# A change to a kernel

A Trainium2 kernel in raw Bass. Each change is traced through the code before it is run; then its result is given, and at the end why.

## The inputs

From the reference program:

~~~python
kernel_name = 'mk_gnn_resnorm_d1_gnn_r8_d41a4d'
_drawn_inputs = setup_inputs
def setup_inputs(seed: int=0):
    np.random.seed(seed)
    _w = jnp.asarray
    def _rec_inputs():
        import jax
        import jax.numpy as jnp
        _gk = jax.random.key(seed)
        x = -0.0001978 + 0.9998 * jax.random.normal(jax.random.fold_in(_gk, 1), (12500, 64), jnp.float32)
        _s = jax.random.randint(jax.random.fold_in(_gk, 2), (100000,), 0, 12500, jnp.int32)
        _d = jax.random.randint(jax.random.fold_in(_gk, 3), (100000,), 0, 12500, jnp.int32)
        _loop = jnp.arange(12500, dtype=jnp.int32)
        src = jnp.concatenate([_s, _d, _loop])
        dst = jnp.concatenate([_d, _s, _loop])
        _o = jnp.argsort(dst, stable=True)
        src = src[_o]
        dst = dst[_o]
        edge_attr_64 = 5.93493e-05 + 1.00006 * jax.random.normal(jax.random.fold_in(_gk, 11), (212500, 64), jnp.float32)
        return (x, src, dst, edge_attr_64)
    x, src, dst, edge_attr_64 = _rec_inputs()
    def _L0_gnn_setup():
        import jax, jax.numpy as jnp
        import numpy as np
        N = 12500
        E = 150000
        D = 64
        def leaky_relu(x, slope=0.2):
            return jnp.where(x >= 0, x, slope * x)
        key = jax.random.key(seed)
        ks = jax.random.split(key, 10)
        indices = jax.random.randint(ks[0], (2, E), 0, N, dtype=jnp.int64)
        features = jax.random.normal(ks[1], (N, D), dtype=jnp.float32)
        e_r = jax.random.normal(ks[2], (E, D), dtype=jnp.float32)
        s = 1.0 / np.sqrt(D)
        W1_w = jax.random.normal(ks[3], (D, D), dtype=jnp.float32) * s
        W1_b = jax.random.normal(ks[4], (D,), dtype=jnp.float32) * s
        W2_w = jax.random.normal(ks[5], (D, D), dtype=jnp.float32) * s
        W2_b = jax.random.normal(ks[6], (D,), dtype=jnp.float32) * s
        Watt_w = jax.random.normal(ks[7], (D, D), dtype=jnp.float32) * s
        Watt_b = jax.random.normal(ks[8], (D,), dtype=jnp.float32) * s
        return {'indices': indices, 'features': features, 'e_r': e_r, 'num_nodes': N, 'W1_w': W1_w, 'W1_b': W1_b, 'W2_w': W2_w, 'W2_b': W2_b, 'Watt_w': Watt_w, 'Watt_b': Watt_b}
    _L0_gnn_all = _L0_gnn_setup()
    _L0_gnn_in = {k: v for k, v in _L0_gnn_all.items() if k in ('W1_w', 'W1_b', 'W2_w', 'W2_b', 'Watt_w', 'Watt_b')}
    del _L0_gnn_all
    return {'x': x, 'src': src, 'dst': dst, 'edge_attr_64': edge_attr_64, 'L0_gnn_W1_w': _L0_gnn_in['W1_w'], 'L0_gnn_W1_b': _L0_gnn_in['W1_b'], 'L0_gnn_W2_w': _L0_gnn_in['W2_w'], 'L0_gnn_W2_b': _L0_gnn_in['W2_b'], 'L0_gnn_Watt_w': _L0_gnn_in['Watt_w'], 'L0_gnn_Watt_b': _L0_gnn_in['Watt_b']}
def setup_inputs(seed=0):
    import zlib
    import numpy as np
    out = dict(_drawn_inputs(seed))
    spreads = {}
    factors = {'L0_gnn_Watt_b': 4.767}
    for name, (base, spread) in spreads.items():
        noise = np.random.default_rng([zlib.crc32(name.encode()), seed]).standard_normal(out[name].shape)
        drawn = base * np.exp(spread * noise) if base else spread * noise
        out[name] = jnp.asarray(drawn.astype(out[name].dtype))
    for name, factor in factors.items():
        out[name] = (out[name] * factor).astype(out[name].dtype)
    return out
~~~

## The kernel

This version passes the check below. Parts that the changes do not touch are left out, as marked.

~~~python
from collections import namedtuple
from contextlib import ExitStack
import concourse.bass as bass
from concourse import mybir
ALU = mybir.AluOpType
ACT = mybir.ActivationFunctionType
AX = mybir.AxisListType
F32 = mybir.dt.float32
BF16 = mybir.dt.bfloat16
I32 = mybir.dt.int32
P = 128
TILES = 15
CHUNK = 4
BUFS = 4
SEARCH_ROW = 1700
STEP = 8
PIECES = 4
MASKED = float(2 ** 100)
FAR = MASKED
LOWEST = -3.0e38
SLOPE = 0.2
EPS_ALPHA = 1e-9
EPS_NORM = 1e-5
Block = namedtuple("Block", "n four two fours twos known")
def at_block(turn, k):
    return Block(turn * BUFS + k, k % BUFS, k % 2, turn + k // BUFS, turn * 2 + k // 2, isinstance(turn, int))
def gnn_layer(nc, x, src, dst, edge_attr, w1, b1, w2, b2, watt, batt, out):
    N, D = x.shape
    E, = src.shape
    BLOCKS = (N + P - 1) // P
    LAST = BLOCKS - 1
    LAST_NODES = N - LAST * P
    W = TILES * P
    WINDOWS = (E + W - 1) // W
    FINAL = WINDOWS - 1
    ROWS = E // SEARCH_ROW
    CHUNKS = [range(a, min(a + CHUNK, TILES)) for a in range(0, TILES, CHUNK)]
    NC = len(CHUNKS)
    PIECE_CHUNKS = [range(a, min(a + 2, NC)) for a in range(0, NC, 2)]
    NP = len(PIECE_CHUNKS)
    ROW = 2 * P
    STEPS = [range(a, min(a + STEP, BLOCKS)) for a in range(0, BLOCKS, STEP)]
    EARLY_STEPS = [(w, c) for w in range(2) for c in range(NC)]
    HEAD_STEPS = len(STEPS) + len(EARLY_STEPS)
    CHECK_STEP, FALLS_STEP, BRANCH_STEP = 5, 9, 10
    PIECE = STEP * (len(STEPS) // PIECES)
    TURNS = (FINAL - 2) // BUFS
    EARLY = LAST - 4
    DEVIATED = [(0, EARLY), (EARLY, LAST), (LAST, BLOCKS)]
    POOLED = [(0, EARLY // 2), (EARLY // 2, EARLY)]
    NORMED = [(EARLY, LAST), (LAST, BLOCKS)]
    SCALE = D ** -0.5
    LANES = ROWS
    STATE = D + 2
    assert BLOCKS * P + P >= N + LANES and (BLOCKS - (PIECES - 1) * PIECE) * STATE <= TILES * (2 * D + 1)
    assert D == 64 and ROWS * SEARCH_ROW == E and BLOCKS % 2 == 0 and TURNS * BUFS + 1 < FINAL
    assert (BLOCKS - (PIECES - 1) * PIECE) * D <= TILES * (2 * D + 1) and BUFS == PIECES
    assert BLOCKS <= P and ROWS <= P and W <= E and LAST_NODES > 0 and NP == 2
    with ExitStack() as ctx:
        def sb(name, shape, dt=F32):
            return ctx.enter_context(nc.sbuf_tensor(name, shape, dt))
        def bank(name, dt=F32):
            return ctx.enter_context(nc.psum_tensor(name, [P, 512 * 4 // mybir.dt.size(dt)], dt))
        def sem(name):
            return ctx.enter_context(nc.semaphore(name))
        def by_chunk(name):
            return [sem(f"{name}_{c}") for c in range(NC)]
        def by_piece(name):
            return [sem(f"{name}_{p}") for p in range(NP)]
        table = nc.dram_tensor("table", (N, 2 * D), F32, kind="Internal").ap()
        state = nc.dram_tensor("state", (BLOCKS * P + P, STATE), F32, kind="Internal").ap()
# ... lines 72 to 112 left out
        h3 = [sb(f"h3_{k}", [P, 3, D], BF16) for k in range(2)]
        xw = [sb(f"xw{k}", [P, D]) for k in range(BUFS)]
        sel = [sb(f"sel{k}", [P, 1]) for k in range(BUFS)]
        hot = [sb(f"hot{k}", [P, TILES, P], BF16) for k in range(BUFS)]
# ... lines 117 to 143 left out
        sum_prodT = sb("sum_prodT", [P, P])
        z1 = sb("z1", [P, D])
        z2 = sb("z2", [P, D])
        y_new = sb("y_new", [P, D])
# ... lines 148 to 158 left out
        def by_partition(t):
            return t[0:LAST * P, :].rearrange("(p b) d -> p b d", p=P)
        falling = hotT[0][:, :, :].rearrange("p g n -> p (g n)")[:, 0:SEARCH_ROW - 1]
        taken = [0]
        def part(width, dt=F32):
            taken[0] += width
            view = spare[0:LANES, taken[0] - width:taken[0]]
            return view if dt is F32 else view.bitcast(dt)
        g_src, g_dst, g_to = part(1, I32), part(1, I32), part(1, I32)
        g_edge, g_source, g_target = part(D), part(2 * D), part(2 * D)
# ... lines 169 to 178 left out
        ps_acc = bank("ps_acc")
# ... lines 180 to 223 left out
        h_in = [sem(f"h_in{k}") for k in range(2)]
        xw_in = [sem(f"xw_in{k}") for k in range(BUFS)]
        h_high = sem("h_high")
        h_left_set = sem("h_left_set")
# ... lines 228 to 252 left out
        spT_sb = sem("spT_sb")
        out_ps = sem("out_ps")
        y_done = sem("y_done")
        own = {name: sem(f"dve_{name}") for name in
               ("rel", "base", "score", "fwd", "bwd", "row", "gap", "first", "last",
                "sum", "den", "rden", "z1", "z2", "y", "bn", "aggr", "rstd", "own")}
        g_lower_set, g_fresh = scored[0], scored[1]
        g_in = edge_in[0], row_in[0], row_in[1]
        g_got = gathered[2][0:3]
        g_put = gathered[3][0]
        g_back = edge_in[1]
        g_added, g_tanh_done = added[0], tanh_done[0]
        g_wide, g_wide_ps = runs_done, rows_ps
        g_args, g_exps = arg_done, weights_done[0]
        g_sent_done, g_sums_ps, g_new_done = row_done, back_ps, hot_ps[0]
        g_own = own["rel"]
        std_ready = sem("std_ready")
        rstd_ready = sem("rstd_ready")
        centred = sem("centred")
        normed = sem("normed")
        pool_centred = sem("pool_centred")
        pool_normed = sem("pool_normed")
        stored = sem("stored")
        block = ctx.enter_context(nc.Block())
        def head_shape(s):
            if s < len(STEPS):
                return P, len(STEPS[s]) * D
            return D, len(CHUNKS[EARLY_STEPS[s - len(STEPS)][1]]) * P
        def pipeline(e, step):
            def turn(t, k):
                step(*(at_block(t, k + j) for j in (-3, -2, -1, 0, 1, 2)))
            for k in range(-1, BUFS):
                turn(0, k)
            with e.Fori(1, TURNS) as t:
                for k in range(BUFS):
                    turn(t, k)
            for k in range(TURNS * BUFS, WINDOWS + 3):
                turn(0, k)
        def exists(b):
            return not b.known or 0 <= b.n < WINDOWS
        def carried(b):
            return not b.known or 0 < b.n < FINAL
        def edge_at(b):
            return E - W if b.known and b.n == FINAL else b.n * W
        def follows(b, n):
            return not b.known or b.n >= n
        def cols(c):
            return CHUNKS[c][0], CHUNKS[c][-1] + 1
        def piece(p):
            return CHUNKS[PIECE_CHUNKS[p][0]][0], CHUNKS[PIECE_CHUNKS[p][-1]][-1] + 1
        def expanded(g):
            k = g % (2 * CHUNK)
            return ps_hd[g // (2 * CHUNK)][:, k * D:(k + 1) * D]
        def node_rows(t, b, a, z):
            return t[:, bass.ds(b.n, 1), a:z].rearrange("p a d -> p (a d)")
        def normalise(e, a, z, centred, normed, count):
            y = hx[:, a:z, 0:D]
            e.tensor_tensor(y, y, stats[:, a:z, 0:1].to_broadcast([P, z - a, D]), ALU.subtract).then_inc(centred, 1)
            e.wait_ge(centred, count)
            e.tensor_tensor(y, y, rstd[:, a:z].rearrange("p (b a) -> p b a", a=1).to_broadcast([P, z - a, D]),
                            ALU.mult).then_inc(normed, 1)
        def is_general(e):
            e.wait_ge(windows_ready, 1)
            return e.value_load(general_i[0:1, 0:1], min_val=0, max_val=2 * E) > 0
        def piece_blocks(e, body):
            for k in range(PIECES):
                a, z = k * PIECE, (k + 1) * PIECE if k < PIECES - 1 else BLOCKS
                with e.Fori(0, z - a) as i:
                    body(Block(i + a, 0, 0, 0, 0, False), k, i)
        @block.sync
        def _(sp):
            def load_x(k):
                a, z = k * PIECE, (k + 1) * PIECE if k < PIECES - 1 else LAST
                sp.dma_start(x_piece[k][:, 0:z - a, :], by_partition(x)[:, a:z, :]).then_inc(x_in[k], 16)
            load_x(0)
            sp.wait_ge(consts, 2)
            for k in range(2):
                sp.dma_start(watt2[k * D:(k + 1) * D, k * D:(k + 1) * D], watt).then_inc(watt_in, 16)
            for k in range(1, PIECES):
                load_x(k)
            sp.dma_start(x_piece[PIECES - 1][0:LAST_NODES, LAST - (PIECES - 1) * PIECE, :], x[LAST * P:N, :]).then_inc(x_in[PIECES - 1], 16)
            sp.dma_start(bases_i[:, 0:FINAL], dst[0:FINAL * W].rearrange("(a w c) -> a w c", a=1, c=W)[:, :, 0:1]
                         .rearrange("a w c -> a (w c)"), allow_slow_non_contiguous=True).then_inc(bases_in, 16)
            for k, e in ((WINDOWS, FINAL * W), (WINDOWS + 1, E - W)):
                sp.dma_start(bases_i[:, k:k + 1], dst[e:e + 1].rearrange("(a e) -> a e", a=1)).then_inc(bases_in, 16)
            sp.dma_start(w12[:, 0, :], w1).then_inc(w12_in, 16)
# ... lines 339 to 342 left out
            def load_indices(b):
                o = edge_at(b)
                for tile, vector in ((src_i[b.four], src), (dst_i[b.four], dst)):
                    sp.dma_start(tile[:, :], vector[bass.ds(o, W)].rearrange("(p g) -> p g", g=TILES))\
                        .then_inc(index_in[b.four], 16)
            sp.wait_ge(old_set, 1)
            sp.dma_start(out[N - P:N, :], y_old[:, :]).then_inc(stored, 16)
# ... lines 350 to 356 left out
            def base_at(b):
                return sp.value_load(base_i[0:1, b.n:b.n + 1] if b.known else base_i[0:1, bass.ds(b.n, 1)],
                                     min_val=0, max_val=N - P)
            def load_edges(b):
                sp.dma_start(edge[b.two][:, :, :],
                             edge_attr[bass.ds(edge_at(b), W), :].rearrange("(p g) d -> p g d", g=TILES))\
                    .then_inc(edge_in[b.two], 16)
            def load_row(b):
                o = edge_at(b)
                if b.known and b.n == 0:
                    sp.dma_start(row_i[0][:, 2:ROW].rearrange("a (p e) -> a p e", e=2),
                                 dst[TILES - 1:P * TILES - 1].rearrange("(a p g) -> a p g", a=1, g=TILES)[:, :, 0:2],
                                 allow_slow_non_contiguous=True).then_inc(row_in[0], 16)
                    sp.dma_start(row_i[0][:, 1:ROW + 1:ROW - 1],
                                 dst[0:2 * (W - 1)].rearrange("(a e c) -> a e c", a=1, c=W - 1)[:, :, 0:1]
                                 .rearrange("a e c -> a (e c)"),
                                 allow_slow_non_contiguous=True).then_inc(row_in[0], 16)
                    return
                sp.dma_start(row_i[b.two][:, 0:ROW].rearrange("a (p e) -> a p e", e=2),
                             dst[bass.ds(o - 1, W)].rearrange("(a p g) -> a p g", a=1, g=TILES)[:, :, 0:2],
# ... lines 377 to 379 left out
            def load_h(b, n):
                sp.dma_start(hw[b.two][:, :], table[bass.ds(n, P), 0:D]).then_inc(h_in[b.two], 16)
            def load_nodes(b, n):
                sp.dma_start(xw[b.four][:, :], x[bass.ds(n, P), :]).then_inc(xw_in[b.four], 16)
            def store_nodes(b, n):
                sp.wait_ge(stored, 16 * (b.n + 1))
                sp.wait_ge(y_done, b.n + 1)
                sp.dma_start(out[bass.ds(n, P), :], y_out[b.two][:, :]).then_inc(stored, 16)
                if b.known and b.n == FINAL - 1:
                    sp.wait_ge(stored, 16 * (FINAL + 1))
                    sp.dma_start(y_old[:, :], out[N - P:N, :]).then_inc(old_in, 16)
            def step(third, before, prev, b, nxt, ahead):
                stores_at = base_at(third) if exists(third) else None
                nodes_at = base_at(b) if exists(b) else None
                h_at = base_at(ahead) if exists(ahead) and follows(ahead, 2) else None
                if exists(nxt):
                    if follows(nxt, 2):
# ... lines 397 to 399 left out
                if exists(b):
# ... lines 401 to 407 left out
                    load_nodes(b, nodes_at)
                if exists(ahead) and follows(ahead, 2):
                    sp.wait_ge(consts, 5)
                    sp.wait_ge(h_left_set, ahead.n - 1)
                    load_indices(ahead)
                    load_h(ahead, h_at)
                if exists(third):
                    store_nodes(third, stores_at)
            def general_tile(t):
                sp.wait_ge(g_put, (t + 1) * 16)
                sp.dma_start(g_edge, edge_attr.rearrange("(p c) d -> p c d", p=LANES)[:, bass.ds(t, 1), :]
                             .rearrange("p c d -> p (c d)")).then_inc(g_in[0], 16)
                for k, tile, vector in ((1, g_src, src), (2, g_dst, dst)):
                    sp.dma_start(tile, vector.rearrange("(p c) -> p c", p=LANES)[:, bass.ds(t, 1)],
                                 allow_slow_non_contiguous=True).then_inc(g_in[k], 16)
# ... lines 423 to 431 left out
                def store(a, z):
                    sp.dma_start(by_partition(out)[:, a:z, :], hx[:, a:z, 0:D])\
                        .then_inc(stored, 16)
# ... lines 435 to 450 left out
        def _(pool):
# ... lines 452 to 458 left out
            for b in (at_block(0, n) for n in range(2)):
                pool.wait_ge(index_in[b.four], 32)
                for c, tiles in enumerate(CHUNKS):
                    for g in tiles:
                        pool.indirect_dma_start(got[b.four][:, g, D:2 * D], None, x,
                                                bass.IndirectOffsetOnAxis(ap=src_i[b.four][:, g:g + 1], axis=0))\
                            .then_inc(gathered[b.four][c], 16)
            pool.wait_ge(consts, 5)
            def gather(third, before, prev, b, nxt, ahead):
                if not exists(b) or not follows(b, 2):
                    return
                freed, loaded = b.n - (BUFS - 1), (b.fours + 1) * 32
                if not b.known:
                    freed, loaded = pool.to_reg(freed), pool.to_reg(loaded)
                    pool.wait_ge(consts, 5)
                pool.wait_ge(index_in[b.four], loaded)
                for c, tiles in enumerate(CHUNKS):
                    if c % 2 == 0 and follows(b, BUFS):
                        pool.wait_ge(consts, 5)
                        pool.wait_ge(summed[c // 2], freed)
                    for g in tiles:
                        pool.indirect_dma_start(got[b.four][:, g, 0:2 * D], None, table,
                                                bass.IndirectOffsetOnAxis(ap=src_i[b.four][:, g:g + 1], axis=0))\
                            .then_inc(gathered[b.four][c], 16)
            def general_tile(t):
                def rows(k, tile, source, index):
                    pool.indirect_dma_start(tile, None, source, bass.IndirectOffsetOnAxis(ap=index, axis=0),
                                            bounds_check=source.shape[0] - 1, oob_is_err=True).then_inc(g_got[k], 16)
                loads, tiles = pool.to_reg((t + 1) * 16), pool.to_reg(t + 1)
                pool.wait_ge(consts, 5)
                pool.wait_ge(g_in[1], loads)
                pool.wait_ge(g_in[2], loads)
                rows(0, g_source, table, g_src)
                rows(1, g_target, table, g_dst)
                rows(2, g_old, state, g_dst)
                pool.wait_ge(consts, 5)
                pool.wait_ge(g_new_done, tiles)
                pool.indirect_dma_start(state, bass.IndirectOffsetOnAxis(ap=g_to, axis=0), g_new, None,
                                        bounds_check=state.shape[0] - 1, oob_is_err=True).then_inc(g_put, 16)
# ... lines 498 to 517 left out
        def _(act):
            def load_indices(b):
                o = edge_at(b)
                for tile, vector in ((src_i[b.four], src), (dst_i[b.four], dst)):
                    act.dma_start(tile[:, :], vector[bass.ds(o, W)].rearrange("(p g) -> p g", g=TILES))\
                        .then_inc(index_in[b.four], 16)
            for n in range(2):
                load_indices(at_block(0, n))
# ... lines 526 to 531 left out
            def copy_xT(s):
                p, n = head_shape(s)
                act.wait_ge(xT_ps, s + 1)
                if s >= 2:
                    act.wait_ge(h_ps, s - 1)
                act.activation(xT[s % 2][0:p, 0:n], ps_hd[s % 2][0:p, 0:n], ACT.Copy).then_inc(xT_sb, 1)
            def place_x(k):
                act.wait_ge(x_in[k], 16 if k < PIECES - 1 else 32)
                a, z = k * PIECE, (k + 1) * PIECE if k < PIECES - 1 else BLOCKS
                act.activation(hx[:, a:z, D:2 * D], x_piece[k][:, :, :], ACT.Copy).then_inc(x_set, 1)
            for s in range(HEAD_STEPS):
                copy_xT(s)
                if s % (PIECE // STEP) == 0 and s // (PIECE // STEP) < PIECES:
                    place_x(s // (PIECE // STEP))
            act.wait_ge(w_ps, 2)
            act.activation(w12T[:, :], ps_misc[:, 0:D], ACT.Copy).then_inc(w_sb, 1)
            def copy_hot(b, p):
                a, z = piece(p)
                act.wait_ge(hot_ps[p], b.n + 1)
                if follows(b, 2):
                    act.wait_ge(hd_ready[p], b.n - 1)
                ps = ps_hot[p][:, 0:(z - a) * P].rearrange("p (g e) -> p g e", e=P)
                if p == NP - 1:
                    if follows(b, BUFS):
                        act.wait_ge(carry_ps, b.n - (BUFS - 1))
                    act.activation(sel[b.four][:, :], ps[:, z - a - 1, P - 1:P], ACT.Copy, bias=1.0, scale=-1.0)
                act.activation(hotT[b.two][:, a:z, :], ps, ACT.Copy, bias=1.0, scale=-1.0).then_inc(hot_sb[p], 1)
            def split_h(b, part):
                if part == 0:
                    act.wait_ge(h_in[b.two], (b.twos + 1) * 16)
                    if follows(b, 2):
                        act.wait_ge(hd_ready[NP - 1], b.n - 1)
                    act.activation(h3[b.two][:, 0, :], hw[b.two][:, :], ACT.Copy, scale=SCALE).then_inc(h_high, 1)
                else:
                    act.wait_ge(h_left_set, b.n + 1)
                    act.activation(h3[b.two][:, 1, :], h_left[:, :], ACT.Copy).then_inc(h_mid, 1)
            def tanh(b, c):
                a, z = cols(c)
                act.wait_ge(added[c], b.n + 1)
                act.activation(edge[b.two][:, a:z, :], edge[b.two][:, a:z, :], ACT.Tanh).then_inc(tanh_done[c], 1)
            def set_ids(b):
                act.wait_ge(index_in[b.four], (b.fours + 1) * 32)
                if follows(b, 1):
                    act.wait_ge(arg_done, b.n)
                ids = dst_i[b.four][:, 0:TILES]
                act.activation(here[:, :], ids, ACT.Copy, scale=FAR)
                act.activation(away[:, :], ids, ACT.Copy, scale=-FAR).then_inc(here_set, 1)
                act.wait_ge(here_set, b.n + 1)
                act.activation(from_first[:, :], ids, ACT.Identity, bias=here[:, 0:1], scale=-FAR)
                act.activation(from_last[:, :], ids, ACT.Identity, bias=away[:, TILES - 1:TILES], scale=FAR)
                act.wait_ge(row_in[b.two], (b.twos + 1) * 32)
                act.activation(row_here[:, :], row_i[b.two][:, :], ACT.Copy, scale=FAR).then_inc(ids_set, 1)
            def weigh(b, p):
                if p == 0:
                    act.wait_ge(arg_done, b.n + 1)
                if follows(b, 1):
                    act.wait_ge(summed[p], b.n)
                if p == 0 and carried(b):
                    if follows(b, 2):
                        act.wait_ge(summed[NP - 1], b.n)
                    act.activation(carry_weight[:, :], carry_arg[:, :], ACT.Exp)
                for g in range(*piece(p)):
                    last = act.activation(weight[:, g, :], hot[b.four][:, g, :], ACT.Exp,
                                          bias=arg[:, g:g + 1], scale=-MASKED)
                last.then_inc(weights_done[p], 1)
            def copy_sum_prod(b):
                act.wait_ge(spT_ps, b.n + 1)
                act.activation(sum_prodT[:, :], m_spT, ACT.Copy).then_inc(spT_sb, 1)
            def deviation(b):
                act.wait_ge(own["aggr"], b.n + 1)
                act.activation(std1[:, :], mean_var[:, 1:2], ACT.Sqrt, bias=eps_col[:, 0:1]).then_inc(std_set, 1)
            def copy_carry(b):
                act.wait_ge(carry_ps, b.n + 1)
                act.activation(carry_row[:, :], m_carry, ACT.Copy).then_inc(carry_sb, 1)
            def deviations(k):
                a, z = DEVIATED[k]
                act.wait_ge(y_done, z)
                act.activation(std[:, a:z], stats[:, a:z, 1], ACT.Sqrt, bias=eps_col[:, 0:1]).then_inc(std_ready, 1)
            def step(third, before, prev, b, nxt, ahead):
                if exists(b):
                    tanh(b, 0)
                    tanh(b, 1)
                if exists(nxt):
                    split_h(nxt, 0)
                    copy_hot(nxt, 0)
                if exists(prev):
                    weigh(prev, 0)
                if exists(b):
                    tanh(b, 2)
                if exists(nxt):
                    split_h(nxt, 1)
                    copy_hot(nxt, 1)
                if exists(prev):
                    weigh(prev, 1)
                if exists(before):
                    copy_sum_prod(before)
                if exists(prev) and carried(prev):
                    copy_carry(before)
                if exists(third):
                    deviation(third)
                if exists(b):
                    tanh(b, 3)
                    set_ids(b)
            def general_tile(t):
                act.wait_ge(g_added, t + 1)
                act.activation(g_edge, g_edge, ACT.Tanh).then_inc(g_tanh_done, 1)
                act.wait_ge(g_args, t + 1)
                act.activation(g_prob, g_arg, ACT.Exp)
                act.activation(g_keep, g_fade, ACT.Exp).then_inc(g_exps, 1)
            with act.If(is_general(act)):
                with act.Fori(0, E // LANES) as t:
                    general_tile(t)
                piece_blocks(act, lambda b, k, i: copy_sum_prod(b))
                for k in range(len(DEVIATED)):
                    deviations(k)
            with act.Else():
                pipeline(act, step)
        @block.tensor
        def _(pe):
            pe.wait_ge(consts, 5)
            pe.wait_ge(watt_in, 32)
            pe.transpose(ps_misc[:, 0:P], watt2[:, :], ident[:, :]).then_inc(w_ps, 1)
            def transpose_x(s):
                if s % (PIECE // STEP) == 0 and s // (PIECE // STEP) < PIECES:
                    k = s // (PIECE // STEP)
                    pe.wait_ge(x_in[k], 16 if k < PIECES - 1 else 32)
                if s >= 2:
                    pe.wait_ge(xT_sb, s - 1)
                for k in range(0, len(STEPS[s]), 2):
                    b = STEPS[s][k]
                    p = min(b // PIECE, PIECES - 1)
                    last = pe.transpose(ps_hd[s % 2][:, k * D:(k + 2) * D],
                                        x_piece[p][:, b - p * PIECE:b - p * PIECE + 2, :].rearrange("p b d -> p (b d)"),
                                        ident[:, :])
                last.then_inc(xT_ps, 1)
            def transpose_early(s):
                w, c = EARLY_STEPS[s - len(STEPS)]
                pe.wait_ge(gathered[w][c], 16 * len(CHUNKS[c]))
                pe.wait_ge(xT_sb, s - 1)
                for k, g in enumerate(CHUNKS[c]):
                    last = pe.transpose(ps_hd[s % 2][0:D, k * P:(k + 1) * P], got[w][:, g, D:2 * D], ident[:, :])
                last.then_inc(xT_ps, 1)
# ... lines 674 to 705 left out
            def transpose_hot(b, p):
                pe.wait_ge(hot_built[PIECE_CHUNKS[p][-1]], b.n + 1)
                if follows(b, 1):
                    pe.wait_ge(hot_sb[p], b.n)
                for g in range(*piece(p)):
                    k = g - piece(p)[0]
                    last = pe.transpose(ps_hot[p][:, k * P:(k + 1) * P],
                                        hot[b.four][:, g, :], ident16[:, :])
                last.then_inc(hot_ps[p], 1)
            def expand(b, p):
                pe.wait_ge(hot_sb[p], b.n + 1)
                if p == 0:
                    pe.wait_ge(h_mid, b.n + 1)
                    pe.wait_ge(h_low, b.n + 1)
                if follows(b, 1):
                    pe.wait_ge(scored[PIECE_CHUNKS[p][-1]], b.n)
                for g in range(*piece(p)):
                    for part in range(3):
                        last = pe.matmul(expanded(g), hotT[b.two][:, g, :], h3[b.two][:, part, :],
                                         start=(part == 0), stop=(part == 2))
                last.then_inc(hd_ready[p], 1)
            def lay_rows(b):
                pe.wait_ge(consts, 5)
                pe.wait_ge(runs_done, b.n + 1)
                if follows(b, 1):
                    pe.wait_ge(row_done, b.n)
                for k in range(2):
                    last = pe.transpose(ps_row[0:1, k:ROW:2], part_max[:, k * (TILES - 1):k * (TILES - 1) + 1],
                                        ident[:, :])
                last.then_inc(rows_ps, 1)
            def lay_back(b):
                pe.wait_ge(consts, 5)
                pe.wait_ge(row_done, b.n + 1)
                if follows(b, 1):
                    pe.wait_ge(arg_done, b.n)
                for k in range(2):
                    last = pe.transpose(m_back[:, k:k + 1], row_max[b.two][0:1, k:ROW:2], ident[0:1, 0:1])
                last.then_inc(back_ps, 1)
            def sum_edges(b, p):
                if p == 0:
                    if follows(b, 1):
                        pe.wait_ge(own["sum"], b.n)
                    if follows(b, 2):
                        pe.wait_ge(own["z1"], b.n - 1)
                pe.wait_ge(weights_done[p], b.n + 1)
                for g in range(*piece(p)):
                    if g == TILES - 1 and carried(b):
                        pe.wait_ge(consts, 5)
                        pe.wait_ge(carry_sb, b.n)
                        pe.matmul(a_sum[0:1, :], carry_weight[:, :], carry_row[:, :], start=False, stop=False)
                    last = pe.matmul(a_sum, weight[:, g, :], got[b.four][:, g, D:2 * D + 1],
                                     start=(g == 0), stop=(g == TILES - 1))
                last.then_inc(summed[p], 1)
            def take_carry(b):
                pe.wait_ge(own["sum"], b.n + 1)
                pe.matmul(m_carry, sel[b.four][:, :], sums[:, :], start=True, stop=True).then_inc(carry_ps, 1)
            def transpose_sum_prod(b):
                pe.wait_ge(sp_done, b.n + 1)
                pe.transpose(m_spT, sum_prod[:, :], ident[:, :]).then_inc(spT_ps, 1)
            def dense(b):
                pe.wait_ge(spT_sb, b.n + 1)
                pe.matmul(a_out, sum_prodT[:, :], w12T[:, :], start=True, stop=True).then_inc(out_ps, 1)
            pe.wait_ge(ones_set, BUFS)
            pe.wait_ge(w_sb, 2)
            pe.wait_ge(numbers_set, 1)
            pe.wait_ge(h_sb, HEAD_STEPS)
            pe.transpose(row_iota, numbers, ident16[:, :]).then_inc(iota_ps, 1)
            def step(third, before, prev, b, nxt, ahead):
                if exists(third):
                    dense(third)
                if exists(b):
                    expand(b, 0)
                if exists(prev):
                    lay_rows(prev)
                if exists(b):
                    expand(b, 1)
                if exists(prev):
                    lay_back(prev)
                if exists(nxt):
                    transpose_hot(nxt, 0)
                    transpose_hot(nxt, 1)
                if exists(prev):
                    sum_edges(prev, 0)
                if exists(before):
                    transpose_sum_prod(before)
                if exists(prev) and carried(prev):
                    take_carry(before)
                if exists(prev):
                    sum_edges(prev, 1)
            def general_tile(t):
                pe.wait_ge(g_wide, t + 1)
                pe.transpose(ps_hd[0][0:LANES, 0:LANES], g_dst_wide, ident[0:LANES, 0:LANES])
                pe.transpose(ps_hd[1][0:LANES, 0:LANES], g_score_wide, ident[0:LANES, 0:LANES])\
                    .then_inc(g_wide_ps, 1)
                pe.wait_ge(g_sent_done, t + 1)
                pe.matmul(ps_sc[0][0:LANES, 0:D + 1], g_same, g_sent, start=True, stop=True).then_inc(g_sums_ps, 1)
            def general_block(b, k, i):
                pe.matmul(a_sum, ident[:, :], state_piece[k][:, bass.ds(i, 1), 0:D + 1].rearrange("p a d -> p (a d)"),
                          start=True, stop=True).then_inc(summed[NP - 1], 1)
                transpose_sum_prod(b)
                dense(b)
                pe.wait_ge(own["z1"], b.n + 1)
            with pe.If(is_general(pe)):
                with pe.Fori(0, E // LANES) as t:
# ... lines 810 to 815 left out
        def _(dve):
            done = [0]
            def link(ins):
                done[0] += 1
                ins.then_inc(dve_c, 1)
                dve.wait_ge(dve_c, done[0])
# ... lines 822 to 849 left out
            def check_bases():
                dve.wait_ge(bases_in, 48)
                link(dve.tensor_copy(bases[:, 0:FINAL], bases_i[:, 0:FINAL]))
                dve.memset(bases[:, 0:1], 0.0)
                dve.memset(bases[:, FINAL:WINDOWS], float(N - P))
                link(dve.tensor_copy(bases[:, WINDOWS:WINDOWS + 2], bases_i[:, WINDOWS:WINDOWS + 2]))
                dve.tensor_copy(base_i[:, :], bases[:, 0:WINDOWS]).then_inc(bases_ready, 1)
                last, edges, final = (bases[:, k:k + 1] for k in (FINAL - 1, WINDOWS + 1, WINDOWS))
                dve.tensor_tensor(rise[:, 0:FINAL - 1], bases[:, 1:FINAL], bases[:, 0:FINAL - 1], ALU.subtract)
                link(dve.tensor_tensor(rise[:, FINAL - 1:FINAL], final, last, ALU.subtract))
                dve.tensor_scalar(wrong[:, 0:FINAL], rise[:, 0:FINAL], float(P - 1), None, ALU.is_gt)
                dve.tensor_scalar(wrong[:, FINAL:FINAL + 1], final, float(N - P), None, ALU.is_lt)
                dve.tensor_scalar(wrong[:, FINAL + 1:FINAL + 2], last, float(N - P), None, ALU.is_gt)
                link(dve.tensor_tensor(wrong[:, FINAL + 2:FINAL + 3], edges, final, ALU.is_ge))
                link(dve.tensor_reduce(over[:, :], wrong[:, 0:FINAL + 3], AX.X, ALU.add))
            def choose():
                dve.wait_ge(head_ps, 1)
                link(dve.tensor_tensor(general[:, :], over[:, :], a_falls, ALU.add))
                dve.tensor_copy(general_i[:, :], general[:, :])
                link(dve.tensor_copy(base_all[:, :], a_bases))
                link(dve.tensor_scalar(valid[:, :], number[:, :], float(N - P), base_all[:, WINDOWS:WINDOWS + 1],
                                       ALU.add, ALU.is_ge))
                dve.tensor_scalar(invalid[:, :], valid[:, :], -1.0, 1.0, ALU.mult, ALU.add).then_inc(windows_ready, 1)
            def step_h(s):
                a, z = STEPS[s][0], STEPS[s][-1] + 1
                dve.wait_ge(h_ps, s + 1)
                dve.tensor_tensor(hx[:, a:z, 0:D], ps_sc[s % 2][:, 0:(z - a) * D].rearrange("p (b d) -> p b d", d=D),
                                  batt_bc[:, :].rearrange("p (a d) -> p a d", a=1).to_broadcast([P, z - a, D]),
                                  ALU.add).then_inc(h_sb, 1)
            def step_early(s):
                w, c = EARLY_STEPS[s - len(STEPS)]
                a, z = cols(c)
                dve.wait_ge(h_ps, s + 1)
                dve.tensor_tensor(got[w][:, a:z, 0:D], ps_sc[s % 2][:, 0:(z - a) * D].rearrange("p (b d) -> p b d", d=D),
                                  batt_bc[:, :].rearrange("p (a d) -> p a d", a=1).to_broadcast([P, z - a, D]),
                                  ALU.add).then_inc(h_sb, 1)
# ... lines 886 to 901 left out
            def chain(name, ins, b):
                ins.then_inc(own[name], 1)
                dve.wait_ge(own[name], b.n + 1)
            def place(b):
                dve.wait_ge(index_in[b.four], (b.fours + 1) * 32)
                if follows(b, 1):
                    dve.wait_ge(hot_built[NC - 1], b.n)
                column = base_all[:, b.n:b.n + 1] if b.known else base_all[:, bass.ds(b.n, 1)]
                chain("base", dve.tensor_copy(base[:, :], column), b)
                chain("rel", dve.tensor_scalar(
                    dst_rel[:, :, :], dst_i[b.four][:, :].rearrange("p (g a) -> p g a", a=1).to_broadcast([P, TILES, 2]),
                    base[:, 0:1], None, ALU.subtract), b)
            def split_h(b, part):
# ... lines 915 to 926 left out
            def build_hot(b, c):
                a, z = cols(c)
                if c == 0 and follows(b, BUFS):
                    dve.wait_ge(weights_done[NP - 1], b.n - (BUFS - 1))
                dve.tensor_tensor(
                    hot[b.four][:, a:z, :].rearrange("p g (n a) -> p g n a", a=2),
                    row_iota.rearrange("p (z n a) -> p z n a", z=1, a=2).to_broadcast([P, z - a, P // 2, 2]),
                    dst_rel[:, a:z, :].rearrange("p g (z a) -> p g z a", z=1).to_broadcast([P, z - a, P // 2, 2]),
                    ALU.not_equal).then_inc(hot_built[c], 1)
            def add(b, c):
                a, z = cols(c)
                if c == 0:
                    dve.wait_ge(edge_in[b.two], (b.twos + 1) * 16)
                dve.wait_ge(gathered[b.four][c], (b.fours + 1) * (16 * (z - a)))
                dve.tensor_tensor(edge[b.two][:, a:z, :], edge[b.two][:, a:z, :], got[b.four][:, a:z, 0:D],
                                  ALU.add).then_inc(added[c], 1)
            def dot(b, c):
                a, z = cols(c)
                dve.wait_ge(consts, 5)
                dve.wait_ge(tanh_done[c], b.n + 1)
                dve.wait_ge(hd_ready[c // 2], b.n + 1)
                for k, g in enumerate(CHUNKS[c]):
                    last = dve.tensor_tensor_reduce(
                        out=edge[b.two][:, g, :], in0=edge[b.two][:, g, :],
                        in1=expanded(g), scale=1.0, scalar=0.0,
                        op0=ALU.mult, op1=ALU.add, accum_out=raw[b.two][:, g:g + 1])
                last.then_inc(scored[c], 1)
            def finish_scores(b):
                dve.wait_ge(scored[NC - 1], b.n + 1)
                chain("score", dve.scalar_tensor_tensor(out=score[:, :], in0=raw[b.two][:, :], scalar=SLOPE,
                                                        in1=raw[b.two][:, :], op0=ALU.mult, op1=ALU.max), b)
                chain("fwd", dve.tensor_tensor_scan(run_max[:, :], gap[:, 0:TILES], score[:, 0:TILES], LOWEST,
                                                    ALU.add, ALU.max), b)
                ends = TILES - 1
                dve.tensor_tensor_scan(part_max[:, ends::-1], gap[:, TILES:0:-1], run_max[:, ends::-1], LOWEST,
                                       ALU.add, ALU.max).then_inc(runs_done, 1)
            def scan_row(b):
                dve.wait_ge(rows_ps, b.n + 1)
                initial = row_max[1 - b.two][:, ROW - 1:ROW] if carried(b) else LOWEST
                chain("row", dve.tensor_tensor_scan(ps_row[0:1, 0:ROW], row_gap[:, 0:ROW], ps_row[0:1, 0:ROW], initial,
                                                    ALU.add, ALU.max), b)
                dve.tensor_tensor_scan(row_max[b.two][:, ROW - 1::-1], row_gap[:, ROW:0:-1], ps_row[0:1, ROW - 1::-1],
                                       LOWEST, ALU.add, ALU.max).then_inc(row_done, 1)
            def exponents(b):
                dve.wait_ge(back_ps, b.n + 1)
                chain("first", dve.scalar_tensor_tensor(out=first_max[:, :], in0=from_first[:, :], scalar=m_back[:, 0:1],
                                                        in1=part_max[:, :], op0=ALU.add, op1=ALU.max), b)
                chain("last", dve.scalar_tensor_tensor(out=edge_max[:, :], in0=from_last[:, :], scalar=m_back[:, 1:2],
                                                       in1=first_max[:, :], op0=ALU.add, op1=ALU.max), b)
                if carried(b):
                    dve.scalar_tensor_tensor(out=carry_arg[:, :], in0=row_max[1 - b.two][:, ROW - 1:ROW],
                                             scalar=row_gap[:, 0:1], in1=row_max[b.two][:, 0:1],
                                             op0=ALU.add, op1=ALU.subtract)
                dve.tensor_tensor(arg[:, 0:TILES], score[:, 0:TILES], edge_max[:, :], ALU.subtract).then_inc(arg_done, 1)
            def set_gaps(b):
                dve.wait_ge(ids_set, b.n + 1)
                dve.wait_ge(arg_done, b.n)
                dve.tensor_tensor(gap[:, 1:TILES], here[:, 0:TILES - 1], here[:, 1:TILES], ALU.subtract)
                chain("gap", dve.tensor_tensor(row_gap[:, 0:ROW], row_here[:, 0:ROW], row_here[:, 1:ROW + 1],
                                               ALU.subtract), b)
            def neighbours(b, xb):
                dve.wait_ge(summed[NP - 1], b.n + 1)
                chain("sum", dve.tensor_copy(sums[:, :], a_sum), b)
                chain("den", dve.tensor_scalar(den[:, :], sums[:, D:D + 1], EPS_ALPHA, None, ALU.add), b)
                chain("rden", dve.reciprocal(rden[:, :], den[:, :]), b)
                dve.tensor_scalar(h_neigh[:, :], sums[:, 0:D], rden[:, 0:1], None, ALU.mult)\
                    .then_inc(h_neigh_done, 1)
                dve.wait_ge(h_neigh_done, b.n + 1)
                dve.tensor_tensor(sum_prod[:, 0:D], h_neigh[:, :], xb, ALU.add)
                dve.tensor_tensor(sum_prod[:, D:2 * D], h_neigh[:, :], xb, ALU.mult).then_inc(sp_done, 1)
            def activated(b):
                dve.wait_ge(own["z1"], b.n + 1)
                chain("z2", dve.scalar_tensor_tensor(out=z2[:, :], in0=z1[:, :], scalar=SLOPE, in1=z1[:, :],
                                                     op0=ALU.mult, op1=ALU.max), b)
            def add_bias(b):
                dve.wait_ge(out_ps, b.n + 1)
                dve.tensor_tensor(z1[:, :], a_out, b12[:, :], ALU.add).then_inc(own["z1"], 1)
            def moments(b):
                dve.bn_stats(bn6[:, :], y_new[:, :]).then_inc(own["bn"], 1)
                dve.wait_ge(consts, 5)
                dve.wait_ge(own["bn"], b.n + 1)
                chain("aggr", dve.bn_aggr(mean_var[:, :], bn6[:, :]), b)
            def finish_nodes(b):
                activated(b)
                chain("y", dve.tensor_tensor(y_new[:, :], xw[b.four][:, :], z2[:, :], ALU.add), b)
                moments(b)
            def normalise_nodes(b):
                dve.wait_ge(std_set, b.n + 1)
                chain("rstd", dve.reciprocal(rstd1[:, :], std1[:, :]), b)
                if b.known and b.n == FINAL:
                    chain("own", dve.tensor_scalar(y_own[:, :], y_new[:, :], mean_var[:, 0:1], rstd1[:, 0:1],
                                                   ALU.subtract, ALU.mult), Block(0, 0, 0, 0, 0, True))
                    chain("own", dve.tensor_scalar(y_own[:, :], y_own[:, :], valid[:, 0:1], None, ALU.mult),
                          Block(1, 0, 0, 0, 0, True))
                    dve.wait_ge(old_in, 16)
                    dve.scalar_tensor_tensor(out=y_out[b.two][:, :], in0=y_old[:, :], scalar=invalid[:, 0:1],
                                             in1=y_own[:, :], op0=ALU.mult, op1=ALU.add).then_inc(y_done, 1)
                    return
                if follows(b, 2):
                    dve.wait_ge(consts, 5)
                    dve.wait_ge(stored, 16 * b.n)
                dve.tensor_scalar(y_out[b.two][:, :], y_new[:, :], mean_var[:, 0:1], rstd1[:, 0:1],
                                  ALU.subtract, ALU.mult).then_inc(y_done, 1)
            def invert(k):
                a, z = DEVIATED[k]
                dve.wait_ge(std_ready, k + 1)
                dve.reciprocal(rstd[:, a:z], std[:, a:z]).then_inc(rstd_ready, 1)
            def normalise_part(k):
                invert(k + 1)
                dve.wait_ge(rstd_ready, k + 2)
                normalise(dve, *NORMED[k], centred, normed, k + 1)
            def step(third, before, prev, b, nxt, ahead):
                if exists(prev):
                    finish_scores(prev)
                if exists(b):
                    add(b, 0)
                if exists(prev):
                    scan_row(prev)
                if exists(nxt):
                    place(nxt)
                    build_hot(nxt, 0)
                    build_hot(nxt, 1)
                if exists(b):
                    add(b, 1)
                    dot(b, 0)
                if exists(nxt):
                    build_hot(nxt, 2)
                    build_hot(nxt, 3)
                if exists(prev):
                    exponents(prev)
                if exists(third):
                    add_bias(third)
                if exists(nxt):
                    split_h(nxt, 0)
                if exists(third):
                    finish_nodes(third)
                if exists(b):
                    add(b, 2)
                    dot(b, 1)
                if exists(before):
                    dve.wait_ge(xw_in[before.four], (before.fours + 1) * 16)
                    neighbours(before, xw[before.four][:, :])
                if exists(nxt):
                    split_h(nxt, 1)
                if exists(b):
                    add(b, 3)
                    dot(b, 2)
                if exists(third):
                    normalise_nodes(third)
                if exists(b):
                    dot(b, 3)
                    set_gaps(b)
            LINKS = 19
            def general_tile(t):
                links = [0]
                def own_next(ins):
                    links[0] += 1
                    ins.then_inc(g_own, 1)
                    dve.wait_ge(g_own, t * LINKS + links[0])
                dve.wait_ge(g_in[2], (t + 1) * 16)
                own_next(dve.tensor_copy(g_dst_f, g_dst))
                own_next(dve.tensor_copy(g_dst_wide, g_dst_f.to_broadcast([LANES, LANES])))
                dve.wait_ge(g_in[0], (t + 1) * 16)
                for k in range(3):
                    dve.wait_ge(g_got[k], (t + 1) * 16)
                dve.tensor_tensor(g_edge, g_edge, g_source[:, 0:D], ALU.add).then_inc(g_added, 1)
                dve.wait_ge(g_tanh_done, t + 1)
                own_next(dve.tensor_tensor(g_edge, g_edge, g_target[:, 0:D], ALU.mult))
                own_next(dve.tensor_reduce(g_raw, g_edge, AX.X, ALU.add))
                own_next(dve.tensor_scalar(g_scaled, g_raw, SCALE, None, ALU.mult))
                own_next(dve.scalar_tensor_tensor(out=g_score, in0=g_scaled, scalar=SLOPE, in1=g_scaled,
                                                  op0=ALU.mult, op1=ALU.max))
                dve.tensor_copy(g_score_wide, g_score.to_broadcast([LANES, LANES])).then_inc(g_wide, 1)
                dve.wait_ge(g_wide_ps, t + 1)
                own_next(dve.tensor_scalar(g_same, ps_hd[0][0:LANES, 0:LANES], g_dst_f, None, ALU.is_equal))
                own_next(dve.tensor_scalar(g_far, ps_hd[0][0:LANES, 0:LANES], g_dst_f, -MASKED,
                                           ALU.not_equal, ALU.mult))
                own_next(dve.tensor_tensor(g_far, g_far, ps_hd[1][0:LANES, 0:LANES], ALU.add))
                own_next(dve.tensor_reduce(g_most, g_far, AX.X, ALU.max))
                own_next(dve.tensor_tensor(g_new[:, D + 1:D + 2], g_most, g_old[:, D + 1:D + 2], ALU.max))
                own_next(dve.tensor_tensor(g_arg, g_score, g_new[:, D + 1:D + 2], ALU.subtract))
                dve.tensor_tensor(g_fade, g_old[:, D + 1:D + 2], g_new[:, D + 1:D + 2], ALU.subtract)\
                    .then_inc(g_args, 1)
                own_next(dve.tensor_tensor(g_before, g_same, g_lower, ALU.mult))
                own_next(dve.tensor_reduce(g_earlier, g_before, AX.X, ALU.max))
                own_next(dve.tensor_tensor(g_rise, g_slot, g_dst_f, ALU.subtract))
                own_next(dve.tensor_tensor(g_move, g_rise, g_earlier, ALU.mult))
                own_next(dve.tensor_tensor(g_scaled, g_dst_f, g_move, ALU.add))
                own_next(dve.tensor_copy(g_to, g_scaled))
                dve.wait_ge(g_exps, t + 1)
                dve.tensor_copy(g_sent[:, D:D + 1], g_prob)
                dve.tensor_scalar(g_sent[:, 0:D], g_source[:, D:2 * D], g_prob, None, ALU.mult)\
                    .then_inc(g_sent_done, 1)
                own_next(dve.tensor_scalar(g_new[:, 0:D + 1], g_old[:, 0:D + 1], g_keep, None, ALU.mult))
                dve.wait_ge(g_sums_ps, t + 1)
                dve.tensor_tensor(g_new[:, 0:D + 1], g_new[:, 0:D + 1], ps_sc[0][0:LANES, 0:D + 1], ALU.add)\
                    .then_inc(g_new_done, 1)
                assert links[0] == LINKS, links
            def general_block(b, k, i):
                neighbours(b, node_rows(hx, b, D, 2 * D))
                add_bias(b)
                activated(b)
                chain("y", dve.tensor_tensor(y_new[:, :], node_rows(hx, b, D, 2 * D), z2[:, :], ALU.add), b)
                dve.tensor_copy(node_rows(hx, b, 0, D), y_new[:, :])
                moments(b)
                dve.tensor_copy(node_rows(stats, b, 0, 2), mean_var[:, :]).then_inc(y_done, 1)
# ... lines 1133 to 1145 left out
_INS = ['x', 'src', 'dst', 'edge_attr_64', 'L0_gnn_W1_w', 'L0_gnn_W1_b', 'L0_gnn_W2_w', 'L0_gnn_W2_b',
        'L0_gnn_Watt_w', 'L0_gnn_Watt_b']
def kernel(**inputs):
# ... lines 1149 to 1153 left out
    for name in _INS:
        a = _np.ascontiguousarray(inputs[name])
        arrays[f"in_{name}"] = a
        args.append(nc.dram_tensor(f"in_{name}", a.shape, mybir.dt.from_np(a.dtype), kind="ExternalInput").ap())
    args.append(nc.dram_tensor("out_0", arrays["in_x"].shape, F32, kind="ExternalOutput").ap())
    gnn_layer(nc, *args)
    r = _run(nc, [arrays], core_ids=[0])
    return r.results[0]["out_0"]
~~~

## The check

Each version is built for the chip and then run in the instruction-level simulator with its race detector on. The run must end, and the outputs must be finite and agree with the reference within bounds. A version can fail by a data race, a semaphore race, a deadlock, NaN or inf, wrong values, a read of memory that it has not written, or a refusal by the build. The simulator fills memory that was never written with NaN and refuses most reads of bytes that still belong to an earlier tile. The race detector takes semaphore waits and drains, with what follows from them, as order. Queue order serves between TensorE's matmuls and transposes, except in the row-tile case below; on another engine it does not order a compute instruction's write after an earlier compute instruction's read, whatever the distance. It also counts as data races, when nothing orders them, two engines on one PSUM bank and 32-partition quadrant, reads included; two matmuls from different row tiles of one tiling mode into one bank and quadrant; and two Pool instructions in which different Q7 cores both read or both write the same 16 partitions, the cores being counted from each operand's start partition. A wait on an engine's compute instruction covers its earlier compute instructions. Most reads of SBUF or PSUM bytes last written under another tensor's name are refused, padding included.

## Change 1, to the kernel above

~~~diff
--- before.py
+++ after.py
@@ -294,6 +294,8 @@
             return not b.known or 0 < b.n < FINAL
         def edge_at(b):
             return E - W if b.known and b.n == FINAL else b.n * W
+        def final(b):
+            return b.known and b.n == FINAL
         def follows(b, n):
             return not b.known or b.n >= n
         def cols(c):
@@ -623,13 +625,16 @@
                     copy_hot(nxt, 1)
                 if exists(prev):
                     weigh(prev, 1)
+                if final(b):
+                    set_ids(b)
+                    tanh(b, 3)
                 if exists(before):
                     copy_sum_prod(before)
                 if exists(prev) and carried(prev):
                     copy_carry(before)
                 if exists(third):
                     deviation(third)
-                if exists(b):
+                if exists(b) and not final(b):
                     tanh(b, 3)
                     set_ids(b)
             def general_tile(t):
@@ -1054,6 +1059,10 @@
                     build_hot(nxt, 3)
                 if exists(prev):
                     exponents(prev)
+                if final(before):
+                    dve.wait_ge(out_ps, third.n + 1)
+                    dve.wait_ge(xw_in[before.four], (before.fours + 1) * 16)
+                    neighbours(before, xw[before.four][:, :])
                 if exists(third):
                     add_bias(third)
                 if exists(nxt):
@@ -1063,7 +1072,7 @@
                 if exists(b):
                     add(b, 2)
                     dot(b, 1)
-                if exists(before):
+                if exists(before) and not final(before):
                     dve.wait_ge(xw_in[before.four], (before.fours + 1) * 16)
                     neighbours(before, xw[before.four][:, :])
                 if exists(nxt):
@@ -1071,11 +1080,13 @@
                 if exists(b):
                     add(b, 3)
                     dot(b, 2)
-                if exists(third):
+                if exists(third) and not final(b):
                     normalise_nodes(third)
                 if exists(b):
                     dot(b, 3)
                     set_gaps(b)
+                if exists(third) and final(b):
+                    normalise_nodes(third)
             LINKS = 19
             def general_tile(t):
                 links = [0]
~~~

### Trace

1. The diff, hunk by hunk.
 - Hunk 1 adds `final(b)`, which is `b.known and b.n == FINAL`. It touches indices only.
 - Hunk 2 (ScalarE `step`): when b is the final window, `set_ids(b)` then `tanh(b, 3)` run ahead of `copy_sum_prod`, `copy_carry` and `deviation`. It touches `here`, `away`, `from_first`, `from_last`, `row_here`, `edge`, `ids_set`, `tanh_done[3]`.
 - Hunk 3 (VectorE `step`): when `before` is the final window, a wait on `out_ps` and `neighbours(before)` move ahead of `add_bias(third)`. It touches `a_sum`, `sums`, `den`, `rden`, `h_neigh`, `sum_prod`, `sp_done`, with `a_out` and `z1` behind them.
 - Hunk 4 suppresses the old place of that `neighbours`.
 - Hunk 5 moves `normalise_nodes(third)` behind `dot(b, 3)` and `set_gaps(b)` when b is final. It touches `y_new`, `mean_var`, `std1`, `rstd1`, `y_out`.

2. Numbers. E = 212500 and W = 1920, so WINDOWS = 111, FINAL = 110 and TURNS = 108 // 4 = 27. The python tail runs `turn(0, k)` for k = 108..113. Inside `Fori`, `known` is False, so `final` returns False before it compares a register. In the first trips (k = -1..3) n is never 110. A middle trip is therefore unchanged. Hunks 2 and 5 act at k = 110 (third 107, before 108, prev 109), and hunks 3 and 4 act at k = 112 (third 109, before 110).

3. Can hunk 2 deadlock at k = 110? ScalarE now runs weigh(109,1), set_ids(110), tanh(110,3), copy_sum_prod(108), copy_carry(108), deviation(107). `set_ids` waits `arg_done` >= 110, raised by exponents(109), which VectorE reaches before add(110,2). `tanh(110,3)` waits `added[3]` >= 111. Before add(110,3), VectorE waits for `out_ps` >= 108 (dense(107), fed by step 109), for `tanh_done[1]`, for `summed[1]` >= 109 from TensorE step 109, and for `tanh_done[2]` at most afterwards. None of these comes from the three ScalarE calls now behind `tanh(110,3)`. TensorE's sum_edges(109,1) does wait `carry_sb` >= 109, but VectorE waits for it only at k = 111. No cycle closes.

4. Do the earlier writes of `set_ids(110)` overwrite live data? `here` and `row_here` were read by set_gaps(109), and `from_first` and `from_last` by exponents(109). `act.wait_ge(arg_done, b.n)` at 110 covers all of these, since a wait on an engine's compute instruction covers its earlier compute instructions. ScalarE's own reads in set_ids(109) come under the same wait, because set_gaps(109) had waited `ids_set` >= 110. The load of `row_i[0]` is awaited with `row_in` >= 56 * 32 = 1792. Part of the SP `step` that issues it is left out, and nothing printed ties it to the moved calls.

5. Hunk 5: is `normalise_nodes(107)` still ordered with its neighbours? It waits `std_set` >= 108 from deviation(107), which ScalarE reaches after tanh(110,3). VectorE has issued add(110,3) by then. The next writer of `y_new` is finish_nodes(108) at k = 111. On VectorE a write after a read needs a wait. finish_scores(110) supplies `chain("score", ...)`, whose instruction is issued after the normalise and whose semaphore is awaited before `y_new` and `mean_var` are rewritten. `y_out[1]` is guarded by `stored` >= 16 * 107, which store_nodes(105) supplies. SP's store_nodes(107) waits `y_done` >= 108, and this is only later, not lost.

6. Hunk 3, progress. At k = 112 the new wait is `out_ps` >= 110. TensorE's dense(109) waits `spT_sb` >= 110, from copy_sum_prod(109) at k = 111. That follows transpose_sum_prod(109), then `sp_done` >= 110 from neighbours(109), which keeps its old place because before = 109 is not final. The wait can be met. `summed[1]` >= 111 comes from sum_edges(110,1) at TensorE step 111, also reachable.

7. Hunk 3, the read of `a_sum`. Could dense(109) be writing `a_out` while `chain("sum", dve.tensor_copy(sums[:, :], a_sum), b)` reads? The new `out_ps` wait puts that matmul before the copy.

8. Which engine uses `a_out` next, and was it relying on the old order? `add_bias(109)` reads it: `dve.tensor_tensor(z1[:, :], a_out, b12[:, :], ALU.add)`. The next writer is dense(110) at TensorE step 113: `pe.wait_ge(spT_sb, b.n + 1)` then `pe.matmul(a_out, sum_prodT[:, :], w12T[:, :], ...)`. `a_out` carries no block index, so both windows use the same bytes. dense(110) waits only `spT_sb` >= 111.
 - Following that back: `spT_sb` 111 comes from copy_sum_prod(110), which waits `spT_ps` >= 111. That comes from transpose_sum_prod(110), which waits `sp_done` >= 111, raised by the last instruction of neighbours(110).
 - Old VectorE order at k = 112: add_bias(109), finish_nodes(109), neighbours(110). `sp_done` 111 therefore covered the read of `a_out`.
 - New order: wait `out_ps` 110, neighbours(110), add_bias(109). The instruction that raises `sp_done` to 111 now precedes the read and says nothing about it.

9. Does another wait on those queues restore it? The only printed TensorE wait on `own["z1"]` in the pipeline is in `sum_edges` (`own["z1"], b.n - 1`). Its last use is sum_edges(110,0) at k = 111, with value 109, which covers add_bias(108) and not add_bias(109), which raises 110. At TensorE step 112, prev = 111 does not exist, so only dense(109) and transpose_sum_prod(110) run. At step 113 dense(110) is the first instruction. ScalarE at k = 112 runs copy_sum_prod(110) and only then deviation(109), which waits `own["aggr"]` >= 110. The increment of `spT_sb` is therefore raised before ScalarE learns that add_bias(109) is over. No path remains.

10. How does this show? In practice add_bias(109) is issued right behind the `sp_done` instruction, while TensorE must still transpose and ScalarE must copy, so the numbers could come out right. For this pair the detector counts only waits and drains, with what follows from them. A VectorE read and a TensorE write of the same PSUM bytes are unordered. The Trainium skill's PSUM page says that TensorE writing and VectorE reading one bank and quadrant at once is a collision that the hardware does not arbitrate. It asks for semaphores by bank and quadrant.

11. Remaining places. `z1` and `z2` are not touched by neighbours. `sum_prod`, rewritten by neighbours(110), was read by transpose_sum_prod(109), and the new `out_ps` >= 110 wait follows it. `xw[2]` is awaited with (27 + 1) * 16 and is only read. `sums` was read for window 109 inside neighbours(109), with `h_neigh_done` chained afterwards. The copy of `sums` by take_carry(109) does not occur, since carried(110) is False.

12. Weighing. The reorderings at k = 110 appear live and ordered, and the added `out_ps` wait protects `a_sum` only. The order that dense(110) had inherited through `sp_done` is gone on every schedule, and no deadlock comes before it. The forecast is a data race on `a_out` between add_bias(109) on VectorE and dense(110) on TensorE.

Verdict before the run: it fails with a data race (chance of passing: 6 in 100).

### Result

The version failed with a data race.

~~~text
PsumBankConflict: PSUM bank conflict (core 0): PE WRITE(ps_acc) and the earlier DVE READ(ps_acc) both use PSUM bank 5, partitions 0-31, and nothing orders them: the earlier instruction is DVE instruction #7370 and engine PE is only synchronized with DVE instructions through #7369.
Prior Instruction I-5525 : DVE TensorTensor wait:S[out_ps]>=110 out=[dt.float32@z1_set:[[64, 128], [1, 64]]] in=[dt.float32@ps_acc_set+256:[[512, 128], [1, 64]], dt.float32@b12_set:[[64, 128], [1, 64]]] op=AluOpType.add  update:S[dve_z1]++1
Current Instruction I-3878 :  PE Matmult wait:S[spT_sb]>=111 out=[dt.float32@ps_acc_set+256:[[512, 128], [1, 64]]] in=[dt.float32@w12T_set:[[64, 128], [1, 64]], dt.float32@sum_prodT_set:[[128, 128], [1, 128]]] start_tensor_calc=True stop_tensor_calc=True tile_size=(128, 128) tile_position=(0, 0)  update:S[out_ps]++1
~~~

## Trying a fix

Steps 8 and 9 found it: I-5525 is `add_bias(109)`, DVE #7370, and I-3878 is `dense(110)`, whose `spT_sb` >= 111 reaches only #7369, the `sp_done` instruction. PE needs `own["z1"]` >= 110 before that matmul; undoing the moved `neighbours` would abandon the change.

~~~diff
--- before.py
+++ after.py
@@ -769,4 +769,6 @@
                 pe.transpose(m_spT, sum_prod[:, :], ident[:, :]).then_inc(spT_ps, 1)
             def dense(b):
+                if final(b):
+                    pe.wait_ge(own["z1"], b.n)
                 pe.wait_ge(spT_sb, b.n + 1)
                 pe.matmul(a_out, sum_prodT[:, :], w12T[:, :], start=True, stop=True).then_inc(out_ps, 1)
~~~

`add_bias(109)` raises `own["z1"]` to 110, so `dense(110)` then follows its read of `a_out`. That instruction needs `out_ps` >= 110 from `dense(109)`, already issued, so no cycle closes; `add_bias(110)` raises 111 only after `dense(110)`. Earlier windows and the general branch stay unchanged. A second fault behind the first remains possible in the left-out bank layout, but steps 4, 5 and 11 leave little room for one. Chance of passing: 91 in 100.

The patched version passed the check.

The pass confirms that TensorE's wait for 110 orders the read before `dense(110)`; the version was not run on a chip. The patch cures the fault and gives up only the unsafe overlap. The same wait in `transpose_sum_prod(110)` would also serve, holding more back. Undoing the moved `neighbours` would have dropped hunks 3 and 4, not "the change". No run tested a hunk alone.

## Why change 1 failed

The deciding rule comes from the check and from the Trainium skill's PSUM page: order two engines' accesses by bank and quadrant, since an overlap raises an error and is not arbitrated. Before the change, `neighbours(110)` stood behind `add_bias(109)`, so its `sp_done` carried the order.

On a chip the read is already queued while two other engines must act, so overlap looks unlikely, but nothing excludes it (not run).

The trace in hindsight. The verdict was right, and by the real cause. Steps 8 and 9 decided it: they followed the order of `a_out` through `sp_done` and found TensorE's last wait on `own["z1"]` one count short.

Step 10's "the numbers could come out right" is a guess about timing that the result does not settle. Step 4 touched the left-out part of the SP `step`, and the verdict does not need it. The patched version keeps the reorderings at k = 110 and the `out_ps` wait, and its pass agrees, for the check, with what steps 3 to 7 concluded.

To carry over. When a block that raises a semaphore is moved ahead of another access on the same engine, list which later conflicting accesses were held back only through that semaphore. In PSUM, any access by another engine to the same bank and quadrant conflicts. A wait added for one region, such as `a_sum`, need not order the next write of another, such as `a_out`; that these two share a bank rests on left-out lines.
